# A change to a kernel

A Trainium2 kernel in raw Bass for eight cores. Each change is traced through the code before it is run; then its result is given, and at the end why.

## The inputs

From the reference program:

~~~python
kernel_name = 'mk_prb_d1_jaxref_r8_ec6bf3'
_drawn_inputs = setup_inputs
def setup_inputs(seed: int=0):
    np.random.seed(seed)
    _w = jnp.asarray
    def _L0_attn_setup():
        import jax, jax.numpy as jnp
        import numpy as np
        import math
        EMB = 128
        HEADS = 16
        B, S = (2, 256)
        key = jax.random.key(seed)
        k_x, k_wq, k_bq, k_wu, k_bu = jax.random.split(key, 5)
        lim = 1.0 / math.sqrt(EMB)
        x = jax.random.normal(k_x, (B, S, EMB), dtype=jnp.float32)
        wq = jax.random.uniform(k_wq, (EMB, EMB), jnp.float32, -lim, lim)
        bq = jax.random.uniform(k_bq, (EMB,), jnp.float32, -lim, lim)
        wu = jax.random.uniform(k_wu, (EMB, EMB), jnp.float32, -lim, lim)
        bu = jax.random.uniform(k_bu, (EMB,), jnp.float32, -lim, lim)
        return {'x': x, 'wq': wq, 'bq': bq, 'wu': wu, 'bu': bu}
    _L0_attn_in = _L0_attn_setup()
    def _L0_ffn_setup():
        import jax, jax.numpy as jnp
        import numpy as np
        D_IN, D_HID = (128, 512)
        def _ternary(key, shape):
            return jax.random.randint(key, shape, -1, 2).astype(jnp.float32)
        def _tlin(x, w, s):
            return jnp.einsum('bsi,oi->bso', x, w) * s
        key = jax.random.key(seed)
        ks = jax.random.split(key, 12)
        inv = lambda fan: 1.0 / np.sqrt(fan).astype(np.float32)
        return {'x': jax.random.normal(ks[0], (4, 256, D_IN), dtype=jnp.float32), 'w1_w': _ternary(ks[1], (D_HID, D_IN)), 'w1_s': jax.random.uniform(ks[2], (D_HID,), dtype=jnp.float32) * inv(D_IN), 'w2_w': _ternary(ks[3], (D_HID, D_IN)), 'w2_s': jax.random.uniform(ks[4], (D_HID,), dtype=jnp.float32) * inv(D_IN), 'h1_w': _ternary(ks[5], (D_HID, D_HID)), 'h1_s': jax.random.uniform(ks[6], (D_HID,), dtype=jnp.float32) * inv(D_HID), 'h2_w': _ternary(ks[7], (D_HID, D_HID)), 'h2_s': jax.random.uniform(ks[8], (D_HID,), dtype=jnp.float32) * inv(D_HID), 'w3_w': _ternary(ks[9], (D_IN, D_HID)), 'w3_s': jax.random.uniform(ks[10], (D_IN,), dtype=jnp.float32) * inv(D_HID)}
    _L0_ffn_in = _L0_ffn_setup()
    _d = {'L0_attn_x': _L0_attn_in['x'], 'L0_attn_wq': _L0_attn_in['wq'], 'L0_attn_bq': _L0_attn_in['bq'], 'L0_attn_wu': _L0_attn_in['wu'], 'L0_attn_bu': _L0_attn_in['bu'], 'L0_ffn_w1_w': _L0_ffn_in['w1_w'], 'L0_ffn_w1_s': _L0_ffn_in['w1_s'], 'L0_ffn_w2_w': _L0_ffn_in['w2_w'], 'L0_ffn_w2_s': _L0_ffn_in['w2_s'], 'L0_ffn_h1_w': _L0_ffn_in['h1_w'], 'L0_ffn_h1_s': _L0_ffn_in['h1_s'], 'L0_ffn_h2_w': _L0_ffn_in['h2_w'], 'L0_ffn_h2_s': _L0_ffn_in['h2_s'], 'L0_ffn_w3_w': _L0_ffn_in['w3_w'], 'L0_ffn_w3_s': _L0_ffn_in['w3_s']}
    _x0 = _d['L0_attn_x']
    _d['L0_attn_x'] = jax.random.normal(jax.random.fold_in(jax.random.key(seed), 1), (32, 256, 128), dtype=_x0.dtype)
    del _x0
    return _d
def setup_inputs(seed=0):
    import zlib
    import numpy as np
    out = dict(_drawn_inputs(seed))
    spreads = {}
    factors = {}
    for name, (base, spread) in spreads.items():
        noise = np.random.default_rng([zlib.crc32(name.encode()), seed]).standard_normal(out[name].shape)
        drawn = base * np.exp(spread * noise) if base else spread * noise
        out[name] = jnp.asarray(drawn.astype(out[name].dtype))
    for name, factor in factors.items():
        out[name] = (out[name] * factor).astype(out[name].dtype)
    return out
~~~

## The kernel

This version passes the check below. Parts that the changes do not touch are left out, as marked.

~~~python
from contextlib import ExitStack
import numpy as np
import concourse.bass as bass
from concourse import mybir
from concourse.alu_op_type import AluOpType as ALU
F32 = mybir.dt.float32
F32R = mybir.dt.float32r
I32 = mybir.dt.int32
I16 = mybir.dt.int16
ACT = mybir.ActivationFunctionType
AX = mybir.AxisListType
CORES = 8
BATCH, SEQ, EMB, HID = 32, 256, 128, 512
TOKENS = BATCH * SEQ // CORES
P = 128
HEADS = 16
HD = EMB // HEADS
NJ = EMB // HD
POS = SEQ
BLOCK_TOK = SEQ // NJ
EPS = 1e-5
SCORE_SCALE = 1.0 / float(np.sqrt(EMB))
TT = 512
TILES = TOKENS // TT
SUB = TT // P
SUBS = TOKENS // P
KB = HID // P
QUAD = 32
QUADS = P // QUAD
HALVES = QUAD // BLOCK_TOK
# ... lines 31 to 36 stand in the diff
W3 = H2 + KB * HID
WCOLS = W3 + KB * P
SECTIONS = (UP, H1), (H1, H2), (H2, W3), (W3, WCOLS)
LOADS = (UP, UP + 2 * P), (UP + 2 * P, UP + 4 * P), (UP + 4 * P, H1), (H1, H2), (H2, W3), (W3, WCOLS)
UP_LOAD = 0, 1, 2, 2
SCALES, BIAS_U = 0, 4 * KB + 1
IDENT = BIAS_U + 1
SMALL_A = IDENT + P
# ... lines 45 to 52 stand in the diff
UP_SLOTS = 3
SCORE_SLOTS = 3
WARM_UPS = 12
RING = 4
STORES = (0, 2), (2, 4), (4, 6), (6, 7), (7, 8)
def fast(nc, io, mem, sem, general):
    bank = mem["bank"]
    x_nat, xn_nat, xn_hi, xn_lo, xn_full = mem["rows"][:, 0], mem["rows"][:, 1], mem["xn_hi"], mem["xn_lo"], mem["xn_full"]
# ... lines 61 to 67 stand in the diff
    y_sum, scales = mem["y_sum"], mem["scales"]
    hidden_in = (up_hi, up_lo), (mid_hi, mid_lo)
    hidden_out = (mid_hi, mid_lo), (up_hi, up_lo)
# ... lines 71 to 77 stand in the diff
        return bank[:, 2 * (k % UP_SLOTS):2 * (k % UP_SLOTS) + 2]
    def hidden_bank(n):
        return bank[:, (4 + n) % 6]
    def score_slot(i):
        first = 2 * ((i + 1) % SCORE_SLOTS)
# ... lines 83 to 90 stand in the diff
        if s >= SUBS - 3:
            return bank[:, s - (SUBS - 3), 0:P]
        return sub_bank(s)[:, 2 * P:3 * P]
    with nc.Block() as block:
        @block.sync
        def _(sp):
            x = io["x"].rearrange("p (u s e) -> u p s e", u=TILES, s=SUB)
            def load_raw(n):
                first, end = LOADS[n]
                sp.dma_start(raw[:, first:end], io["weights"][:, first:end]).then_inc(sem[f"raw_loaded{n}"], 16)
            def move_turned(s):
                sp.wait_ge(sem["turned"], 2 * (s + 1))
                if s < 2:
                    sp.wait_ge(sem["up_done"], UNITS)
                elif s < RING:
# ... lines 106 to 113 stand in the diff
                else:
                    sp.wait_ge(sem["attention_added"], end)
                sp.dma_start(io["out"][:, first * P:end * P], y_sum[:, first * P:end * P]).then_inc(sem["y_stored"], 16)
            sp.dma_start(x_nat[:, 0], x[0]).then_inc(sem["x_loaded0"], 16)
            sp.dma_start(mem["small"][:, 0:SMALL_A], io["small"][:, 0:SMALL_A]).then_inc(sem["small_a_loaded"], 16)
            sp.dma_start(x_nat[:, 1], x[1]).then_inc(sem["x_loaded1"], 16)
# ... lines 120 to 122 left out
            sp.wait_ge(sem["x_loaded0"], 16)
            load_raw(3)
            sp.dma_start(mem["small"][:, SMALL_A:SMALL], io["small"][:, SMALL_A:SMALL]).then_inc(sem["small_b_loaded"], 16)
# ... lines 126 to 131 stand in the diff
                store(first, end)
            general["sync"](sp)
# ... lines 134 to 140 stand in the diff
                nc.gpsimd.tensor_tensor(mem["rstd"][:, u], mem["var_eps"][:, u], mem["minus_half"][:], ALU.pow).then_inc(sem["rstd_ready"], 1)
            def round_up_weights(b):
                pool.wait_ge(sem[f"raw_loaded{UP_LOAD[b]}"], 16)
                at = UP + 2 * b * P
                nc.gpsimd.tensor_copy(w_hi[:, at:at + 2 * P], raw[:, at:at + 2 * P]).then_inc(sem["up_rounded"], 1)
            def round_weights(n):
# ... lines 147 to 153 stand in the diff
            def square_norms(u):
                pool.wait_ge(sem["q_added"], u + 1)
                q = q_full[:, u].rearrange("p s e -> p (s e)")
                nc.gpsimd.tensor_tensor(q_square[:, u], q, q, ALU.mult).then_inc(sem["squared"], 1)
                heads = q_square[:, u].rearrange("p (n d) -> p n d", d=HD)
                for step, half in enumerate((HD // 2, HD // 4, HD // 8)):
                    pool.wait_ge(sem["squared"], 4 * u + step + 1)
                    to = heads[:, :, 0:half] if half > 1 else mem["norms"][:, u * SUB * NJ:(u + 1) * SUB * NJ].unsqueeze(2)
                    nc.gpsimd.tensor_tensor(to, heads[:, :, 0:half], heads[:, :, half:2 * half], ALU.add).then_inc(sem["squared"], 1)
            def q_low(u):
                pool.wait_ge(sem["q_high_done"], u + 1)
                parts = q_parts[:, u].rearrange("p s j c d -> p (s j) c d")
                nc.gpsimd.tensor_tensor(parts[:, :, 1], q_full[:, u].rearrange("p s (j d) -> p (s j) d", d=HD), parts[:, :, 0].bitcast(F32),
                                        ALU.subtract).then_inc(sem["q_low_done"], 1)
            def gated_high(k):
                pool.wait_ge(sem["gated"], k + 1)
                nc.gpsimd.tensor_copy(up_hi[:, k // KB, k % KB], hf[:, k]).then_inc(sem["gated_high_pool"], 1)
            def gated_low(k):
# ... lines 172 to 177 stand in the diff
            round_up_weights(2)
            round_up_weights(3)
# ... lines 180 to 184 left out
            square_norms(0)
# ... lines 186 to 191 stand in the diff
            dve.memset(mid_lo[:, 0, 0].bitcast(F32), 0.0).then_inc(sem["zeros_set"], 1)
            dve.memset(mem["ones_row"][:], 1.0).then_inc(sem["ones_ready"], 1)
            def statistics(u):
                dve.wait_ge(sem[f"x_loaded{u}"], 16)
                for s in range(SUB):
                    nc.vector.bn_stats(out=mem["stats"][:, u, s], in_=x_nat[:, u, s]).then_inc(sem["stats_done"], 1)
            def variance(u):
                dve.wait_ge(sem["stats_done"], SUB * (u + 1))
                for s in range(SUB):
                    nc.vector.bn_aggr(out=mem["moments"][:, u, s], in_=mem["stats"][:, u, s]).then_inc(sem["moments_done"], 1)
                dve.wait_ge(sem["moments_done"], SUB * (u + 1))
                nc.vector.tensor_scalar(mem["var_eps"][:, u], mem["moments"][:, u, :, 1], EPS, None, ALU.add).then_inc(sem["var_ready"], 1)
            def centre(s):
                dve.wait_ge(sem["moments_done"], s + 1)
                nc.vector.tensor_scalar(xn_nat[:, 0, s], x_nat[:, 0, s], mem["moments"][:, 0, s, 0:1], None, ALU.subtract).then_inc(sem["centred"], 1)
            def scale(s):
                dve.wait_ge(sem["rstd_ready"], 1)
                dve.wait_ge(sem["centred"], s + 1)
                nc.vector.tensor_scalar(xn_nat[:, 0, s], xn_nat[:, 0, s], mem["rstd"][:, 0, s:s + 1], None, ALU.mult).then_inc(sem["scaled"], 1)
            def normalise(u):
                dve.wait_ge(sem["moments_done"], SUB * (u + 1))
                dve.wait_ge(sem["rstd_ready"], u + 1)
                for s in range(SUB):
                    nc.vector.tensor_scalar(xn_nat[:, u, s], x_nat[:, u, s], mem["moments"][:, u, s, 0:1], mem["rstd"][:, u, s:s + 1],
                                            ALU.subtract, ALU.mult).then_inc(sem["normed"], 1)
            def xn_low(u):
                dve.wait_ge(sem["transposed"], u + 1)
                dve.wait_ge(sem["xn_hi_done"], u + 1)
                nc.vector.tensor_tensor(xn_lo[:, u], sub_bank(u), xn_hi[:, u].bitcast(F32), ALU.subtract).then_inc(sem["xn_lo_done"], 1)
# ... lines 221 to 223 left out
                                        mem["bias_q"].unsqueeze(1).broadcast_to([P, SUB, P]), ALU.add).then_inc(sem["q_added"], 1)
# ... lines 225 to 230 left out
                dve.wait_ge(sem["gated_high_done"], k - 1)
                high, low = up_hi[:, k // KB, k % KB], up_lo[:, k // KB, k % KB]
                nc.vector.tensor_tensor(low, hf[:, k], high.bitcast(F32), ALU.subtract).then_inc(sem["gated_low_done"], 1)
# ... lines 234 to 243 left out
            def judge_weights(n):
                first, end = SECTIONS[n]
# ... lines 246 to 255 left out
            def largest_norms():
                dve.wait_ge(sem["squared"], 4 * TILES)
                nc.vector.tensor_reduce(out=mem["largest"][:, 0:1], in_=mem["norms"][:], axis=AX.X, op=ALU.max).then_inc(sem["largest_done"], 1)
            def peak_score():
                dve.wait_ge(sem["largest_flipped"], 1)
# ... lines 261 to 272 stand in the diff
                dve.wait_ge(sem["flag_steps"], 2)
# ... lines 274 to 276 left out
                nc.vector.tensor_scalar(mem["flag"][:], parts[:, 1:2], -1.0, None, ALU.not_equal).then_inc(sem["flag_ready"], 1)
            def turn(s):
                src = q_parts[:, s // SUB, s % SUB].bitcast(F32)
                dve.wait_ge(sem["q_low_done"], s // SUB + 1)
                if s < 2:
# ... lines 282 to 300 stand in the diff
                by_head = o_tok[:, s % 2].rearrange("p (j v) -> p j v", v=QUAD)
                dve.wait_ge(sem["o_turned"], s + 1)
                nc.vector.reciprocal(o_inv[:, s % 2], by_head[:, :, HD]).then_inc(sem["o_inverted"], 1)
                dve.wait_ge(sem["o_inverted"], s + 1)
                if s >= 2:
                    dve.wait_ge(sem["o_flipped"], s - 1)
                nc.vector.tensor_tensor(o_nat[:, s % 2].rearrange("p (j d) -> p j d", d=HD), by_head[:, :, 0:HD],
                                        o_inv[:, s % 2].unsqueeze(2).broadcast_to([P, NJ, HD]), ALU.mult).then_inc(sem["o_normed"], 1)
            def features_out(s):
                dve.wait_ge(sem["o_flipped"], s + 1)
                if s >= 2:
                    dve.wait_ge(sem["projected"], s - 1)
                nc.vector.tensor_copy(o_feat[:, 0, (s % 2) * P:(s % 2 + 1) * P], flip_area(s)).then_inc(sem["o_copied"], 1)
            def add_attention(s):
                dve.wait_ge(sem["projected"], s + 1)
                dve.wait_ge(sem["ff_added"], s // SUB + 1)
                to = y_sum[:, s * P:(s + 1) * P]
                nc.vector.scalar_tensor_tensor(out=to, in0=project_area(s), scalar=mem["bias_u"], in1=to, op0=ALU.add, op1=ALU.add
                                               ).then_inc(sem["attention_added"], 1)
            def add_feed_forward(u):
                dve.wait_ge(sem["down_done"], u + 1)
                dve.wait_ge(sem["xT_loaded"], 16)
                to = y_sum[:, u * TT:(u + 1) * TT]
# ... lines 324 to 344 left out
            for n in range(2 * UNITS):
# ... lines 346 to 364 left out
                if n == 11:
# ... lines 366 to 375 stand in the diff
            turn(3)
            add_feed_forward(1)
# ... lines 378 to 392 stand in the diff
        @block.scalar
# ... lines 394 to 402 stand in the diff
                nc.scalar.activation(xn_nat[:, 0, s], xn_nat[:, 0, s], ACT.Identity, scale=mem["rstd"][:, 0, s:s + 1]).then_inc(sem["scaled_act"], 1)
            def round_up_weights(b):
                act.wait_ge(sem[f"raw_loaded{UP_LOAD[b]}"], 16)
                at = UP + 2 * b * P
                nc.scalar.activation(w_hi[:, at:at + 2 * P], raw[:, at:at + 2 * P], ACT.Identity).then_inc(sem["up_rounded_act"], 1)
            def xn_high(u):
                act.wait_ge(sem["transposed"], u + 1)
                nc.scalar.activation(xn_hi[:, u], sub_bank(u), ACT.Identity).then_inc(sem["xn_hi_done"], 1)
            def xn_whole(u):
                act.wait_ge(sem["xn_lo_done"], u + 1)
                nc.scalar.activation(xn_full[:, u], sub_bank(u), ACT.Identity).then_inc(sem["xn_full_done"], 1)
# ... lines 414 to 420 left out
                nc.scalar.activation(up_hi[:, k // KB, k % KB], hf[:, k], ACT.Identity).then_inc(sem["gated_high_done"], 1)
            def q_high(u):
                act.wait_ge(sem["q_added"], u + 1)
# ... lines 424 to 438 left out
                act.wait_ge(sem["scores_done"], 2 * n + half + 1)
# ... lines 440 to 442 left out
                    act.wait_ge(sem["pv_done"], n - E_RING + 1)
# ... lines 444 to 446 left out
                act.wait_ge(sem["o_flipped"], s + 1)
                act.wait_ge(sem["projected"], s - 1)
                nc.scalar.activation(o_feat[:, 0, (s % 2) * P:(s % 2 + 1) * P], flip_area(s), ACT.Identity).then_inc(sem["tail_copied"], 1)
            def last_sums(s):
                act.wait_ge(sem["projected"], s + 1)
# ... lines 452 to 456 left out
            act.wait_ge(sem["ones_ready"], 1)
# ... lines 458 to 473 left out
            for n in range(2 * UNITS):
                gelu(n)
                if n < 2 * UNITS - 1:
# ... lines 477 to 479 left out
                if n == 3:
# ... lines 481 to 488 stand in the diff
                for half in range(2):
                    exponents(n, half)
            general["scalar"](act, last_blocks)
        @block.tensor
        def _(pe):
            def warm_up(times, to):
                for _ in range(times):
                    nc.tensor.matmul(to, zeros[:, 0:P], zeros, start=True, stop=True)
            def flip_inputs(u):
                for s in range(SUB) if u else (0, 2, 1, 3):
                    if u:
                        pe.wait_ge(sem["normed"], s + 1)
                    elif s < SUB // 2:
                        pe.wait_ge(sem["scaled"], s + 1)
                    else:
                        pe.wait_ge(sem["scaled_act"], s - SUB // 2 + 1)
                    last = nc.tensor.transpose(sub_bank(u)[:, s * P:(s + 1) * P], xn_nat[:, u, s], mem["ident"])
                last.then_inc(sem["transposed"], 1)
            def q_product(u):
                if u == 0:
                    pe.wait_ge(sem["small_b_loaded"], 16)
                pe.wait_ge(sem["xn_full_done"], u + 1)
                pe.wait_ge(sem["xn_hi_done"], u + 1)
                pe.wait_ge(sem["xn_lo_done"], u + 1)
                for s in range(SUB):
                    last = nc.tensor.matmul(sub_bank(u)[:, s * P:(s + 1) * P], xn_full[:, u, s * P:(s + 1) * P], mem["wq"], start=True, stop=True)
                last.then_inc(sem["q_product"], 1)
            def up(k):
                u, b = divmod(k, KB)
                if u == 0 and b == 1:
                    pe.wait_ge(sem["up_rounded_act"], 1)
                elif u == 0:
                    pe.wait_ge(sem["up_rounded"], max(b, 1))
                if b == 0:
                    pe.wait_ge(sem["xn_hi_done"], u + 1)
                if k >= UP_SLOTS:
                    pe.wait_ge(sem["gated"], k - UP_SLOTS + 1)
                for n, a in enumerate((xn_hi, xn_lo)):
                    if b == 0 and n == 1:
                        pe.wait_ge(sem["xn_lo_done"], u + 1)
                    for half in range(2):
                        at = UP + (2 * b + half) * P
                        last = nc.tensor.matmul(up_slot(k)[:, half], w_hi[:, at:at + P], a[:, u], start=(n == 0), stop=(n == 1))
                last.then_inc(sem["up_done"], 1)
            def hidden(n):
# ... lines 534 to 536 left out
                at = (H1, H2)[layer] + b * P
# ... lines 538 to 541 left out
                for i in range(KB):
                    if k == 0:
                        pe.wait_ge(sem["w_rounded"], layer * KB + i + 1)
                    if b == 0:
# ... lines 546 to 548 left out
                            pe.wait_ge(sem["gated_low_pool"], i + 1)
                        else:
                            pe.wait_ge(sem["gated_low_done"], u * KB + i - 1)
                    for part, h in enumerate((high, low)):
                        last = nc.tensor.matmul(hidden_bank(n), w_hi[:, at + i * HID:at + i * HID + P], h[:, u, i], start=(i == 0 and part == 0),
                                                stop=(i == KB - 1 and part == 1))
                last.then_inc(sem["hidden_done"], 1)
            def down(u):
                if u == 0:
                    pe.wait_ge(sem["w_rounded"], 2 * KB + 1)
# ... lines 559 to 565 stand in the diff
                        last = nc.tensor.matmul(sub_bank(u), w_hi[:, W3 + i * P:W3 + (i + 1) * P], h[:, u, i], start=(i == 0 and part == 0),
                                                stop=(i == KB - 1 and part == 1))
                last.then_inc(sem["down_done"], 1)
            def flip_largest():
                pe.wait_ge(sem["largest_done"], 1)
                pe.wait_ge(sem["q_added"], 1)
                nc.tensor.transpose(flip_area(0)[0:1], mem["largest"][:, 0:1], mem["ident"]).then_inc(sem["largest_flipped"], 1)
            def spread_peak():
                pe.wait_ge(sem["peak_done"], 1)
                pe.wait_ge(sem["ones_ready"], 1)
                nc.tensor.matmul(project_area(0)[:, 0:1], mem["ones_row"][:], mem["peak"][:, 0:1], start=True, stop=True).then_inc(sem["peak_spread"], 1)
            def flip_worst():
# ... lines 578 to 597 stand in the diff
                    pe.wait_ge(sem[f"moved{s % RING}"], 16 * (s // RING + 1))
                last = {}
                for c in range(CHUNKS):
# ... lines 601 to 614 stand in the diff
                        pe.wait_ge(sem["o_copied"], s - 1)
                    else:
                        pe.wait_ge(sem["attention_added"], s - 1)
                for c in range(CHUNKS):
# ... lines 619 to 625 stand in the diff
                pe.wait_ge(sem["o_normed"], s + 1)
                nc.tensor.transpose(flip_area(s), o_nat[:, s % 2], mem["ident"]).then_inc(sem["o_flipped"], 1)
            def project(s):
# ... lines 629 to 636 stand in the diff
                pe.wait_ge(sem["ff_added"], TILES)
                nc.tensor.matmul(project_area(s), mem["ident"], y_sum[:, s * P:(s + 1) * P], start=True, stop=False)
            def project_onto_sums(s):
                pe.wait_ge(sem["tail_copied"], s - (SUBS - 2) + 1)
                nc.tensor.matmul(project_area(s), mem["wu"], o_feat[:, 0, (s % 2) * P:(s % 2 + 1) * P], start=False, stop=True).then_inc(sem["projected"], 1)
# ... lines 642 to 654 left out
            for n in range(2 * UNITS - 1):
# ... lines 656 to 659 left out
                    q_product(1)
                if n == 10:
# ... lines 662 to 671 stand in the diff
            pe.wait_ge(sem["low_done"], 14)
            scores(0, (1,))
# ... lines 674 to 676 left out
            pe.wait_ge(sem["exp_done"], 1)
            scores(1, (1,))
            down(1)
            for n in range(2, GROUPS):
                s, h = divmod(n, HALVES)
                if n == GROUPS - 2:
                    ahead = pe.mark_branch_hint_location()
                pe.wait_ge(sem["exp_done"], 2 * n - 1)
# ... lines 685 to 691 stand in the diff
            project(SUBS - 3)
            weighted_values(GROUPS - 2)
            weighted_values(GROUPS - 1)
            flag = general["flagged"](pe)
            flip_outputs(SUBS - 2)
            old_sums(SUBS - 2)
            old_sums(SUBS - 1)
            general["tensor"](pe, flag, ahead, last_blocks)
def general_programs(nc, io, mem, sem):
    ring, pair, misc = mem["bank"][:, 0:4], mem["bank"][:, 4:6], mem["bank"][:, 6:8]
    xn, scales, y_sum = mem["xn_full"], mem["scales"], mem["y_sum"]
    raw = mem["raw"]
# ... lines 704 to 710 stand in the diff
    blocks = [(s, h, g) for s in range(SUBS) for h in range(HALVES) for g in range(QUADS)]
    per_sub = HALVES * QUADS
# ... lines 713 to 715 left out
    def flagged(engine):
        engine.wait_ge(sem["flag_ready"], 1)
        return engine.value_load(mem["flag"][0:1, 0:1])
    def sync(sp):
        flag = flagged(sp)
# ... lines 721 to 726 left out
    def gpsimd(pool):
        flag = flagged(pool)
        pool.wait_ge(sem["pv_done"], GROUPS)
        with pool.If(flag != 0):
            pool.memset(values, 1.0).then_inc(s_("ones_set"), 1)
    def tensor(pe, flag, ahead, last_blocks):
        def up(k, u, b):
            if k >= 1:
                pe.wait_ge(s_("gated"), k)
            for half in range(2):
                at = UP + (2 * b + half) * P
                last = nc.tensor.matmul(ring[:, half], raw[:, at:at + P], xn[:, u], start=True, stop=True)
            last.then_inc(s_("up_done"), 1)
        def hidden(n, layer, u, b):
# ... lines 741 to 744 left out
            h, at = ((hidden_a, H1), (hidden_b, H2))[layer]
            for i in range(KB):
                last = nc.tensor.matmul(ring[:, 0], raw[:, at + i * HID + b * P:at + i * HID + (b + 1) * P], h[:, u, i],
# ... lines 748 to 792 left out
            nc.tensor.matmul(ring[:, 3, 0:P], mem["wu"], o_feat, start=True, stop=True).then_inc(s_("projected"), 1)
        pe.br_eq(flag, 0, on_true="tensor_last", on_false="tensor_general").branch_hint(ahead)
# ... lines 795 to 812 left out
        flag = flagged(act)
        act.br_eq(flag, 0, on_true="scalar_last", on_false="scalar_general")
# ... lines 815 to 835 left out
    def vector(dve, flag, ahead):
# ... lines 837 to 857 left out
            nc.vector.tensor_copy(values[:, :, 0:HD], ring[:, 2, 0:CHUNKS * HD].rearrange("p (c d) -> p c d", d=HD)).then_inc(s_("v_out"), 1)
            dve.wait_ge(s_("scores_done"), n + 1)
            nc.vector.tensor_reduce(out=mem["row_max"][:], in_=ring[:, 0].rearrange("p (c k) -> p c k", c=CHUNKS), axis=AX.X, op=ALU.max
                                    ).then_inc(s_("max_done"), 1)
            dve.wait_ge(s_("max_done"), n + 1)
            nc.vector.tensor_scalar(mem["row_shift"][:], mem["row_max"][:], -SCORE_SCALE, None, ALU.mult).then_inc(s_("shift_ready"), 1)
            dve.wait_ge(s_("flipped"), n + 1)
            nc.vector.tensor_copy(key_probs.rearrange("p c q -> p (c q)"), ring[:, 1]).then_inc(s_("probs_out"), 1)
        def outputs(s):
# ... lines 867 to 875 left out
            nc.vector.tensor_copy(o_feat, misc[:, 1, 0:P]).then_inc(s_("o_copied"), 1)
            dve.wait_ge(s_("projected"), s + 1)
            dve.wait_ge(s_("ff_added"), TILES)
            to = y_sum[:, s * P:(s + 1) * P]
            nc.vector.scalar_tensor_tensor(out=to, in0=ring[:, 3, 0:P], scalar=mem["bias_u"], in1=to, op0=ALU.add, op1=ALU.add
                                           ).then_inc(s_("attention_added"), 1)
        dve.br_eq(flag, 0, on_true="vector_end", on_false="vector_general").branch_hint(ahead)
        with nc.body("vector_general", valid_engines=[dve.engine]):
# ... lines 884 to 887 left out
            for s in range(SUBS):
# ... lines 889 to 892 left out
            dve.br("vector_end")
# ... lines 894 to 903 stand in the diff
    "max_done shift_ready exp_done flipped probs_out pv_done o_turned o_inverted o_normed o_flipped o_copied projected attention_added").split()]
INPUTS = ("x", "xT", "weights", "small")
def build(nc, arrays):
    io = {n: nc.dram_tensor(f"in_{n}", arrays[f"in_{n}"].shape, F32, kind="ExternalInput").ap() for n in INPUTS}
    io["out"] = nc.dram_tensor("out_T", (EMB, TOKENS), F32, kind="ExternalOutput").ap()
    with ExitStack() as keep:
        mem = {}
        def sbuf(stack, name, shape, dtype=F32):
            mem[name] = stack.enter_context(nc.sbuf_tensor(name, shape, dtype))
        def psum(stack, name, shape):
            mem[name] = stack.enter_context(nc.psum_tensor(name, shape, F32))
        for name, shape, dtype in (
                ("small", [P, SMALL], F32), ("y_sum", [P, TOKENS], F32),
                ("xn_full", [P, TILES, TT], F32), ("q_full", [P, TILES, SUB, P], F32),
# ... lines 918 to 937 stand in the diff
            fast(nc, io, mem, sem, general_programs(nc, io, mem, sem))
def kernel(L0_attn_x, L0_attn_wq, L0_attn_bq, L0_attn_wu, L0_attn_bu, L0_ffn_w1_w, L0_ffn_w1_s, L0_ffn_w2_w, L0_ffn_w2_s,
# ... lines 940 to 942 left out
    def laid(a):
        return np.ascontiguousarray(np.asarray(a))
    def inputs_down(w):
# ... lines 946 to 960 stand in the diff
    nc = bacc.Bacc("TRN2", target_bir_lowering=False, num_devices=1)
    build(nc, arrays[0])
    result = run_bass_kernel_spmd(nc, arrays, core_ids=list(range(CORES)))
    return laid(np.concatenate([r["out_T"].T for r in result.results])).reshape(BATCH, SEQ, EMB)
~~~

## The check

Each version is built for the chip and then run in the instruction-level simulator with its race detector on. The run must end, and the outputs must be finite and agree with the reference within bounds. A version can fail by a data race, a semaphore race, a deadlock, NaN or inf, wrong values, a read of memory that it has not written, or a refusal by the build. The simulator fills memory that was never written with NaN and refuses most reads of bytes that still belong to an earlier tile.

## Change 1, to the kernel above

~~~diff
--- before.py
+++ after.py
@@ -31,6 +31,8 @@
 PARTS = QUAD // HD
 CHUNKS = POS // P
 GROUPS = SUBS * HALVES
+PAIRS = NJ // CHUNKS
+PAIR = CHUNKS * HD
 UP = 0
 H1 = UP + 2 * HID
 H2 = H1 + KB * HID
@@ -45,8 +47,7 @@
 WQ = SMALL_A
 BIAS_Q = WQ + P
 WU = BIAS_Q + P
-PICK = WU + P
-SMALL = PICK + QUADS * HD
+SMALL = WU + P
 LARGEST_EXPONENT = 60.0
 E_RING = 3
 UNITS = TILES * KB
@@ -61,7 +62,8 @@
     raw, w_hi = mem["raw"], mem["w_hi"]
     hf, silu_out = mem["hf"], mem["probs"][:, E_RING - 1].rearrange("p h g n -> p (h g) n")
     up_hi, up_lo, mid_hi, mid_lo = mem["up_hi"], mem["up_lo"], mem["mid_hi"], mem["mid_lo"]
-    q_full, v_aug, probs = mem["q_full"], mem["v_aug"], mem["probs"]
+    q_full, probs = mem["q_full"], mem["probs"]
+    v_aug = hf[:].rearrange("p k t -> p (k t)").rearrange("p (s n f) -> p s n f", s=SUBS, n=P // BLOCK_TOK)
     q_square = mem["o_feat"]
     q_parts, turned = mem["q_parts"], mem["rows"][:].rearrange("p n u s e -> p n u (s e)")
     o_tok, o_inv, o_nat, o_feat = mem["o_tok"], mem["o_inv"], mem["o_nat"], mem["o_feat"]
@@ -71,7 +73,7 @@
     zeros = mid_lo[:, 0, 0]
     moved_slots = xn_hi[:], xn_lo[:], mid_hi[:, :, 0], mid_hi[:, :, 1]
     def keys(s):
-        return moved_slots[s % RING][:, 0].rearrange("p (h n) -> p h n", h=HALVES)
+        return moved_slots[s % RING][:, 0].rearrange("p (h c n) -> p h c n", h=HALVES, c=CHUNKS)
     def queries(s):
         return moved_slots[s % RING][:, 1].rearrange("p (h n) -> p h n", h=HALVES)
     def up_slot(k):
@@ -83,8 +85,8 @@
         return bank[:, first:first + 2]
     def sub_bank(s):
         return bank[:, 6 + s % 2]
-    def values_area(s):
-        return sub_bank(s)[:, 0:P]
+    def weighted(s, h, c, g):
+        return v_aug[:, s, g * HALVES + h].rearrange("p (a b d) -> p b a d", b=CHUNKS, d=HD)[:, c]
     def flip_area(s):
         return sub_bank(s)[:, P:2 * P]
     def project_area(s):
@@ -106,8 +108,17 @@
                     sp.wait_ge(sem["hidden_done"], 2 * UNITS)
                 else:
                     sp.wait_ge(sem["scores_done"], 2 * HALVES * (s - RING + 1))
-                    sp.wait_ge(sem["v_done"], s - RING + 1)
                 sp.dma_start(moved_slots[s % RING].bitcast(F32), turned[:, s % 2]).then_inc(sem[f"moved{s % RING}"], 16)
+            def move_values(u):
+                sp.wait_ge(sem["q_added"], u + 1)
+                if u == 0:
+                    sp.wait_ge(sem["gated_high_done"], UNITS - 2)
+                    sp.wait_ge(sem["gated_low_done"], UNITS - 2)
+                    sp.wait_ge(sem["gated_low_pool"], 2)
+                for s in range(u * SUB, (u + 1) * SUB):
+                    for n in range(P // BLOCK_TOK):
+                        sp.dma_start(v_aug[:, s, n, 0:PAIR], q_full[n * BLOCK_TOK:(n + 1) * BLOCK_TOK, u, s % SUB].rearrange("t (m e) -> t m e", m=PAIRS)
+                                     ).then_inc(sem[f"v_moved{s}"], 16)
             def store(first, end):
                 if end > SUBS - 2:
                     sp.wait_ge(sem["tail_added"], end - (SUBS - 2))
@@ -126,6 +137,8 @@
             sp.dma_start(y_sum[:], io["xT"]).then_inc(sem["xT_loaded"], 16)
             load_raw(4)
             load_raw(5)
+            for u in range(TILES):
+                move_values(u)
             for s in range(SUBS):
                 move_turned(s)
             for first, end in STORES:
@@ -134,7 +147,6 @@
         @block.gpsimd
         def _(pool):
             pool.memset(mem["minus_half"][:], -0.5).then_inc(sem["const_set"], 1)
-            pool.memset(v_aug[:], 1.0).then_inc(sem["ones_set"], 1)
             pool.wait_ge(sem["const_set"], 1)
             def power(u):
                 pool.wait_ge(sem["var_ready"], u + 1)
@@ -147,7 +159,7 @@
                 first, end = SECTIONS[n]
                 pool.wait_ge(sem[f"raw_loaded{n + 2}"], 16)
                 for at in range(first, end, HID):
-                    if n == 1 and at == first + 2 * HID:
+                    if n == 1 and at == first + 3 * HID:
                         gated_high(1)
                         gated_low(1)
                     nc.gpsimd.tensor_copy(w_hi[:, at:at + HID], raw[:, at:at + HID]).then_inc(sem["w_rounded"], 1)
@@ -172,6 +184,11 @@
                 pool.wait_ge(sem["gated_high_pool"], k + 1)
                 high, low = up_hi[:, k // KB, k % KB], up_lo[:, k // KB, k % KB]
                 nc.gpsimd.tensor_tensor(low, hf[:, k], high.bitcast(F32), ALU.subtract).then_inc(sem["gated_low_pool"], 1)
+            def set_ones():
+                pool.wait_ge(sem["gated_high_done"], UNITS - 2)
+                pool.wait_ge(sem["gated_low_done"], UNITS - 2)
+                pool.wait_ge(sem["gated_low_pool"], 2)
+                pool.memset(v_aug[:, :, :, PAIR:], 1.0).then_inc(sem["ones_set"], 1)
             power(0)
             round_up_weights(0)
             power(1)
@@ -186,6 +203,7 @@
             q_low(1)
             square_norms(1)
             round_weights(3)
+            set_ones()
             general["gpsimd"](pool)
         @block.vector
         def _(dve):
@@ -261,12 +279,10 @@
                 nc.vector.tensor_reduce(out=mem["peak"][:, 0:1], in_=flip_area(0)[0:1], axis=AX.X, op=ALU.max).then_inc(sem["peak_done"], 1)
             def shift():
                 dve.wait_ge(sem["peak_spread"], 1)
-                dve.wait_ge(sem["v_done"], 1)
                 nc.vector.tensor_scalar(mem["shift"][:], project_area(0)[:, 0:1], -SCORE_SCALE, None, ALU.mult).then_inc(sem["shift_ready"], 1)
             def raise_flag():
                 parts = mem["flag_parts"]
                 dve.wait_ge(sem["worst_flipped"], 1)
-                dve.wait_ge(sem["v_done"], 2)
                 dve.wait_ge(sem["peak_done"], 1)
                 nc.vector.tensor_reduce(out=mem["peak"][:, 1:2], in_=flip_area(1)[0:1], axis=AX.X, op=ALU.max).then_inc(sem["flag_steps"], 1)
                 nc.vector.tensor_scalar(parts[:, 0:1], mem["peak"][:, 0:1], LARGEST_EXPONENT / SCORE_SCALE, None, ALU.is_le).then_inc(sem["flag_steps"], 1)
@@ -282,19 +298,10 @@
                     dve.wait_ge(sem["transposed"], TILES)
                 else:
                     dve.wait_ge(sem[f"moved{(s - 2) % RING}"], 16 * ((s - 2) // RING + 1))
-                nc.vector.transpose(turned[:, s % 2, 0].rearrange("p (h j t) -> p j h t", h=HALVES, j=NJ),
+                nc.vector.transpose(turned[:, s % 2, 0].rearrange("p (h c t m) -> p m c h t", h=HALVES, c=CHUNKS, m=PAIRS),
                                     src.rearrange("p j c d -> p j (c d)").unsqueeze(2).broadcast_to([P, NJ, 2, 2 * HD])).then_inc(sem["turned"], 1)
                 nc.vector.transpose(turned[:, s % 2, 1].rearrange("p (h j t) -> p j h t", h=HALVES, j=NJ),
                                     src.unsqueeze(3).broadcast_to([P, NJ, 2, 2, HD])).then_inc(sem["turned"], 1)
-            def values_out(s):
-                dve.wait_ge(sem["v_done"], s + 1)
-                if s == 0:
-                    dve.wait_ge(sem["ones_set"], 1)
-                if s >= 2:
-                    dve.wait_ge(sem["pv_done"], HALVES * (s - 1))
-                    dve.wait_ge(sem["o_flipped"], s - 1)
-                nc.vector.tensor_copy(v_aug[:, s % 2].rearrange("p h c g v -> p (h c g) v")[:, :, 0:HD],
-                                      values_area(s).rearrange("p (n d) -> p n d", d=HD)).then_inc(sem["v_out"], 1)
             def turn_outputs(s):
                 dve.wait_ge(sem["pv_done"], HALVES * (s + 1))
                 nc.vector.transpose(o_tok[:, s % 2], sub_bank(s)).then_inc(sem["o_turned"], 1)
@@ -366,10 +373,8 @@
                     peak_score()
                 if n == 13:
                     shift()
-                    values_out(0)
                 if n == 14:
                     raise_flag()
-                    values_out(1)
                 hidden_low(n)
             turn(2)
             add_feed_forward(0)
@@ -378,15 +383,12 @@
             for s in range(SUBS - 2):
                 turn_outputs(s)
                 if s == SUBS - 3:
-                    features_out(s)
-                values_out(s + 2)
-                if s < SUBS - 3:
-                    features_out(s)
+                    ahead = dve.mark_branch_hint_location()
+                    flag = general["flagged"](dve)
+                features_out(s)
                 if s + RING < SUBS:
                     turn(s + RING)
                 add_attention(s)
-            ahead = dve.mark_branch_hint_location()
-            flag = general["flagged"](dve)
             turn_outputs(SUBS - 2)
             turn_outputs(SUBS - 1)
             general["vector"](dve, flag, ahead)
@@ -394,9 +396,6 @@
         def _(act):
             def load_table(function):
                 nc.scalar.activation(mem["table_row"][:], mem["ones_row"][0:1, 0:1], function).then_inc(sem["tables_loaded"], 1)
-            def round_pick():
-                act.wait_ge(sem["small_b_loaded"], 16)
-                nc.scalar.activation(mem["pick"][:], mem["small"][:, PICK:PICK + QUADS * HD], ACT.Identity).then_inc(sem["pick_ready"], 1)
             def scale(s):
                 act.wait_ge(sem["rstd_ready"], 1)
                 act.wait_ge(sem["centred"], s + 1)
@@ -481,8 +480,6 @@
                     q_high(0)
                 if n == 4:
                     q_high(1)
-                if n == 6:
-                    round_pick()
             act.wait_ge(sem["tables_loaded"], 2)
             load_table(ACT.Exp)
             for n in range(GROUPS):
@@ -559,7 +556,6 @@
                     pe.wait_ge(sem["shift_ready"], 1)
                 else:
                     pe.wait_ge(sem["flag_ready"], 1)
-                pe.wait_ge(sem["v_out"], u + 1)
                 for i in range(KB):
                     pe.wait_ge(sem["low_done"], UNITS + u * KB + i + 1)
                     for part, h in enumerate((up_hi, up_lo)):
@@ -578,20 +574,6 @@
                 pe.wait_ge(sem["worst_ready"], 1)
                 pe.wait_ge(sem["q_added"], 2)
                 nc.tensor.transpose(flip_area(1)[0:1], mem["largest"][:, 1:2], mem["ident"]).then_inc(sem["worst_flipped"], 1)
-            def values(s):
-                pe.wait_ge(sem[f"moved{s % RING}"], 16 * (s // RING + 1))
-                if s == 0:
-                    pe.wait_ge(sem["pick_ready"], 1)
-                if s < 2:
-                    pe.wait_ge(sem["q_added"], s + 1)
-                    pe.wait_ge(sem["peak_done"], 1)
-                else:
-                    pe.wait_ge(sem["o_turned"], s - 1)
-                for piece in range(HALVES * CHUNKS):
-                    h, c = divmod(piece, CHUNKS)
-                    last = nc.tensor.matmul(values_area(s)[:, piece * QUADS * HD:(piece + 1) * QUADS * HD], keys(s)[:, h, c * P:(c + 1) * P],
-                                            mem["pick"][:], start=True, stop=True)
-                last.then_inc(sem["v_done"], 1)
             def scores(n, halves):
                 s, h = divmod(n, HALVES)
                 if h == 0:
@@ -601,14 +583,16 @@
                     for g in range(2 * halves[0], 2 * halves[-1] + 2):
                         rows = slice(g * QUAD, (g + 1) * QUAD)
                         to = score_slot(2 * n + g // 2)[:, g % 2, c * POS:(c + 1) * POS]
-                        last = nc.tensor.matmul(to, keys(s)[rows, h, c * P:(c + 1) * P], queries(s)[rows, h], start=True, stop=True)
+                        last = nc.tensor.matmul(to, keys(s)[rows, h, c], queries(s)[rows, h], start=True, stop=True)
                         if c == CHUNKS - 1 and g % 2 == 1:
                             last.then_inc(sem["scores_done"], 1)
             def weighted_values(n):
                 s, h = divmod(n, HALVES)
                 pe.wait_ge(sem["exp_done"], 2 * n + 2)
                 if h == 0:
-                    pe.wait_ge(sem["v_out"], s + 1)
+                    pe.wait_ge(sem[f"v_moved{s}"], 16 * (P // BLOCK_TOK))
+                    if s == 0:
+                        pe.wait_ge(sem["ones_set"], 1)
                     if s < 2:
                         pe.wait_ge(sem["ff_added"], s + 1)
                     elif s == SUBS - 1:
@@ -619,7 +603,7 @@
                     for g in range(QUADS):
                         rows = slice(g * QUAD, (g + 1) * QUAD)
                         out = sub_bank(s)[rows].rearrange("p (j t) -> p j t", j=NJ)[:, :, h * BLOCK_TOK:(h + 1) * BLOCK_TOK]
-                        last = nc.tensor.matmul(out, v_aug[:, s % 2, h, c, g], probs[:, n % E_RING, g // 2, g % 2, c * POS:(c + 1) * POS],
+                        last = nc.tensor.matmul(out, weighted(s, h, c, g), probs[:, n % E_RING, g // 2, g % 2, c * POS:(c + 1) * POS],
                                                 start=(c == 0), stop=(c == CHUNKS - 1))
                 last.then_inc(sem["pv_done"], 1)
             def flip_outputs(s):
@@ -629,8 +613,6 @@
                 pe.wait_ge(sem["o_copied"], s + 1)
                 if s == SUBS - 3:
                     pe.wait_ge(sem["exp_done"], 2 * GROUPS - 2)
-                else:
-                    pe.wait_ge(sem["v_out"], s + 3)
                 nc.tensor.matmul(project_area(s), mem["wu"], o_feat[:, 0, (s % 2) * P:(s % 2 + 1) * P], start=True, stop=True).then_inc(sem["projected"], 1)
             def old_sums(s):
                 pe.wait_ge(sem["exp_done"], 2 * GROUPS)
@@ -662,10 +644,8 @@
                     flip_largest()
                 if n == 12:
                     spread_peak()
-                    values(0)
                 if n == 13:
                     flip_worst()
-                    values(1)
             pe.wait_ge(sem["low_done"], 12)
             scores(0, (0,))
             hidden(2 * UNITS - 1)
@@ -685,7 +665,6 @@
                 scores(n, (0, 1))
                 weighted_values(n - 2)
                 if h == 0 and s >= 2:
-                    values(s)
                     flip_outputs(s - 2)
                 if h == 1 and 2 <= s < SUBS - 1:
                     project(s - 2)
@@ -704,7 +683,7 @@
     hidden_a = mem["hf"][:].rearrange("p (u b) t -> p u b t", u=TILES)
     hidden_b = mem["probs"][:, 0:TILES].rearrange("p u i j t -> p u (i j) t")
     gate_out = mem["probs"][:, E_RING - 1, 0, 0]
-    heads, values = mem["rows"][:, 0, 0].rearrange("p s e -> p (s e)").rearrange("p (h n) -> p h n", h=HALVES), mem["v_aug"][:, 0, 0, :, 0]
+    heads, values = mem["rows"][:, 0, 0].rearrange("p s e -> p (s e)").rearrange("p (h n) -> p h n", h=HALVES), mem["values"][:]
     row_probs, key_probs = (mem["probs"][:, 0, 0, half].rearrange("p (c k) -> p c k", c=CHUNKS) for half in range(2))
     o_tok, o_inv, o_nat, o_feat = mem["o_tok"][:, 0], mem["o_inv"][:, 0], mem["o_nat"][:, 0], mem["o_feat"][:, 0, 0:P]
     units = [(u, b) for u in range(TILES) for b in range(KB)]
@@ -894,10 +873,10 @@
         nc.switch_bb("vector_end")
     return {"sync": sync, "gpsimd": gpsimd, "tensor": tensor, "scalar": scalar, "vector": vector, "flagged": flagged}
 SEMS = ("x_loaded0 x_loaded1 small_a_loaded small_b_loaded raw_loaded0 raw_loaded1 raw_loaded2 raw_loaded3 raw_loaded4 raw_loaded5 xT_loaded y_stored zeros_set tables_loaded const_set "
-        "var_ready centred scaled scaled_act ones_ready pick_ready stats_done moments_done rstd_ready normed transposed xn_hi_done xn_full_done xn_lo_done up_rounded up_rounded_act w_rounded "
+        "var_ready centred scaled scaled_act ones_ready stats_done moments_done rstd_ready normed transposed xn_hi_done xn_full_done xn_lo_done up_rounded up_rounded_act w_rounded "
         "q_product q_added q_high_done q_low_done turned moved0 moved1 moved2 moved3 ones_set squared largest_done largest_flipped peak_done peak_spread shift_ready "
         "weights_judged up_done silu_done gated gated_high_done gated_high_pool gated_low_done gated_low_pool hidden_done gelu_done high_done last_high_done low_done down_done ff_added "
-        "v_done v_out scores_done exp_done pv_done o_turned o_inverted o_normed o_flipped o_copied projected attention_added tail_copied tail_added "
+        "v_moved0 v_moved1 v_moved2 v_moved3 v_moved4 v_moved5 v_moved6 v_moved7 scores_done exp_done pv_done o_turned o_inverted o_normed o_flipped o_copied projected attention_added tail_copied tail_added "
         "worst_ready worst_flipped flag_steps flag_ready").split()
 GENERAL_SEMS = [f"general_{n}" for n in (
     "xT_loaded stored up_done silu_done gated hidden_done gelu_done down_done ff_added heads_turned v_done v_out ones_set scores_done "
@@ -918,20 +897,20 @@
                 ("ones_row", [1, P], F32), ("peak", [1, 2], F32), ("largest", [P, 2], F32), ("flag", [1, 1], I32)):
             sbuf(keep, name, shape, dtype)
         for name, first, end in (("scales", SCALES, BIAS_U), ("bias_u", BIAS_U, IDENT), ("ident", IDENT, SMALL_A), ("wq", WQ, BIAS_Q),
-                                 ("bias_q", BIAS_Q, WU), ("wu", WU, PICK)):
+                                 ("bias_q", BIAS_Q, WU), ("wu", WU, SMALL)):
             mem[name] = mem["small"][:, first:end]
         sem = {n: keep.enter_context(nc.semaphore(n)) for n in SEMS + GENERAL_SEMS}
         psum(keep, "bank", [P, 8, TT])
         with ExitStack() as own:
             for name, shape, dtype in (
                     ("rows", [P, 2, TILES, SUB, P], F32), ("xn_hi", [P, TILES, TT], F32R), ("xn_lo", [P, TILES, TT], F32R),
-                    ("w_hi", [P, WCOLS], F32R), ("pick", [P, QUADS * HD], F32R), ("flag_parts", [1, 2], F32), ("row_max", [P, CHUNKS], F32), ("row_shift", [P, CHUNKS], F32), ("table_row", [1, 1], F32),
+                    ("w_hi", [P, WCOLS], F32R), ("flag_parts", [1, 2], F32), ("row_max", [P, CHUNKS], F32), ("row_shift", [P, CHUNKS], F32), ("table_row", [1, 1], F32),
                     ("stats", [P, TILES, SUB, 6], F32), ("moments", [P, TILES, SUB, 2], F32), ("rstd", [P, TILES, SUB], F32), ("var_eps", [P, TILES, SUB], F32), ("minus_half", [P, SUB], F32),
                     ("raw", [P, WCOLS], F32), ("low_bits", [P, len(SECTIONS)], F32),
                     ("hf", [P, 8, TT], F32),
                     ("up_hi", [P, TILES, KB, TT], F32R), ("up_lo", [P, TILES, KB, TT], F32R), ("mid_hi", [P, TILES, KB, TT], F32R), ("mid_lo", [P, TILES, KB, TT], F32R),
                     ("norms", [P, SUBS * NJ], F32), ("shift", [P, 1], F32),
-                    ("q_parts", [P, TILES, SUB, NJ, 2, HD], F32R), ("v_aug", [P, 2, HALVES, CHUNKS, QUADS, QUAD], F32),
+                    ("q_parts", [P, TILES, SUB, NJ, 2, HD], F32R), ("values", [P, CHUNKS, QUAD], F32),
                     ("probs", [P, E_RING, 2, 2, CHUNKS * POS], F32), ("o_tok", [P, 2, TT], F32), ("o_inv", [P, 2, NJ], F32), ("o_nat", [P, 2, P], F32),
                     ("o_feat", [P, TILES, TT], F32)):
                 sbuf(own, name, shape, dtype)
@@ -946,15 +925,10 @@
         return np.asarray(w).T.reshape(-1, P, w.shape[0]).transpose(1, 0, 2).reshape(P, -1)
     def columns(v):
         return np.asarray(v).reshape(-1, P).T
-    pick = np.zeros((QUADS, PARTS, HD, QUADS, HD), np.float32)
-    for g in range(QUADS):
-        for d in range(HD):
-            pick[g, 0:2, d, g, d] = 1
     up_pairs = np.stack([inputs_down(w).reshape(P, KB, P) for w in (L0_ffn_w1_w, L0_ffn_w2_w)], axis=2).reshape(P, -1)
     weights = laid(np.concatenate([up_pairs] + [inputs_down(w) for w in (L0_ffn_h1_w, L0_ffn_h2_w, L0_ffn_w3_w)], axis=1))
     small = [columns(v) for v in (L0_ffn_w1_s, L0_ffn_w2_s, L0_ffn_h1_s, L0_ffn_h2_s, L0_ffn_w3_s, L0_attn_bu)]
-    small += [np.eye(P, dtype=np.float32), np.asarray(L0_attn_wq).T, np.tile(np.asarray(L0_attn_bq), (P, 1)), np.asarray(L0_attn_wu).T,
-              pick.reshape(P, QUADS * HD)]
+    small += [np.eye(P, dtype=np.float32), np.asarray(L0_attn_wq).T, np.tile(np.asarray(L0_attn_bq), (P, 1)), np.asarray(L0_attn_wu).T]
     small = laid(np.concatenate(small, axis=1))
     x = laid(L0_attn_x).reshape(CORES, TOKENS, EMB)
     arrays = [{"in_x": laid(mine.reshape(SUBS, P, EMB).transpose(1, 0, 2).reshape(P, SUBS * EMB)), "in_xT": laid(mine.T), "in_weights": weights, "in_small": small} for mine in x]
~~~

### Trace

1. Hunks, in order.
- Constants: `PAIRS = NJ // CHUNKS` is 8 and `PAIR = CHUNKS * HD` is 16. `PICK` goes and `SMALL` shrinks.
- `v_aug` becomes a view of `hf`. `keys` gains a chunk dimension, `values_area` goes, and `weighted` is new.
- Sync: `move_turned` loses its `v_done` wait. `move_values` adds 64 DMAs on `v_moved0..7`.
- Pool: the ones memset moves to `set_ones` near the end, and `gated_high(1)`/`gated_low(1)` run one weight block later.
- Vector: the `v_done` waits and `values_out` go, the key transpose has a new output order, and the flag load moves earlier.
- Scalar: `round_pick` goes.
- Tensor: `values` goes, along with the `v_out` waits in `down`, `project` and `weighted_values`. New waits are `v_moved{s}` and `ones_set`.
- General path: `values` is its own buffer. Semaphores, allocations and host inputs follow.

2. Shape of the alias. `hf` is `[P, 8, TT]`, 4096 floats per partition. Split as s=8, n=128/16=8, that leaves f=64. Values fill 0:16 and ones fill 16:64. `weighted` splits 64 as a=4, b=2, d=8, so chunk c takes a*16 + c*8 + d. With a=0 it gives eight values, and a=1..3 give 24 ones, 32 columns in all. `by_head[:, :, HD]` reads column 8, which is a=1, d=0, a one. The denominator is right.

3. Do key order and value order agree? The source block is `q_full[n*16:(n+1)*16]`, viewed `[16, 8, 16]`, and it goes to 128 partitions. Partition t*8+m gets columns m*16..m*16+15, so c picks j=2m+c. The key transpose writes `(h c t m)`, column h*256 + c*128 + t*8 + m, while the walk `m c` over the output meets the input's j = 2m+c. `keys(s)[:, h, c]` is therefore 128 keys at t*8+m. For m=0, c=1, t=0, the key is head part 1 of token 0, and the value row at partition 0, chunk 1 is q columns 8..15, also part 1. For t=15, m=7, c=1, both give partition 127, j=15. They match.

4. Block index: the quadrant row g holds tokens 32g + 16h + t, so the block is 2g+h, and `weighted` takes `g * HALVES + h`. Queries keep their order, and the output layout stays `(j t)`.

5. Are the operands legal? The transpose output has four free dimensions (8, 2, 2, 16) besides partitions. The Trainium skill's SBUF page describes an operand as partition channels plus a 4-D element layout, so it fits. The query transpose already has a five-dimension input beside a four-dimension output, so the ranks of the two sides may differ there. The stationary operand `[P, 4, 8]` has two free dimensions with steps 16 and 1, inside one row, 32 columns for 32 output partitions. How the builder treats its rank is not printed. The DMA steps partitions only in dim 0 on both sides, and its element counts are 2048 and 2048. Whether the builder wants equal shape tuples is likewise not printed.

6. Does anything still use `hf` when `v_aug` is written? `gated_low(k)` on DVE waits `gated_high_done, k - 1`, so ACT's first is k=2, and `hidden` waits `gated_low_done` at i-1. ACT and DVE each cover k=2..7, six increments, and pool covers 0 and 1. `move_values(0)` waits 6, 6 and 2, the full totals. Pool's high read precedes its low through `gated_high_pool`. Every printed reader of `hf[:, k]` is covered. The body of `gelu` and most of `hidden_low` are left out, so whether they use `hf` is not visible.

7. `move_values(1)` adds `q_added` 2 and follows the first waits on the same queue. `set_ones` repeats the three waits before its memset, whose columns 16:64 are disjoint from the DMAs' 0:16. Ones and values need no mutual order.

8. Consumer side. Eight DMAs on each `v_moved{s}` total 128, and PE waits `16 * (P // BLOCK_TOK)` = 128. Sharing one semaphore is sound because only the full total is awaited. `ones_set` is awaited at s=0, and later groups follow on the same queue.

9. Can sync stall? Its new waits need up-phase work and q, neither of which needs `moved0`. DVE's `turn(2)` and `turn(3)` need `moved0` and `moved1`, which need `up_done` 8 and turns 0 and 1. `moved2` needs `hidden_done` 16, and the printed PE order issues all of `hidden` before `weighted_values`. No cycle appears.

10. Pool's later `gated_high(1)`: blocks H1+0, +512 and +1024 raise `w_rounded` by three, needing only `raw_loaded3`. Then `gated` 2 is awaited. `hidden(0)` at i=1 wants the pool count 2, merely later. PE's `up` does not depend on this, so `gated` 2 arrives.

11. Removed PSUM waits. In `shift`, DVE reads bank 6 after `peak_spread`. PE's next bank 6 write is `down(0)`, behind `shift_ready`. In `raise_flag`, bank 7 is next written by `down(1)`, behind `flag_ready`. `scores(0, ...)` uses banks 2 to 5. `down` no longer meets a `values_out` read, because none exists.

12. Bank 6/7 in the steady loop. At n=2s, PE writes group 2s-2, sub s-1, behind `attention_added` s-2, which is `add_attention(s-3)`, the last DVE read of that bank. `flip_outputs(s-2)` waits `o_normed`, after the transpose read. `project(s-2)` waits `o_copied`, after the feature read. The old `v_out` wait guarded only the deleted copy. For s=7 the wait is `o_copied` 6, with project 5 moved to a low bank, as before.

13. Key slots: `move_turned(4)` waits `scores_done` 4, both halves of both groups of sub 0. `values` was the only other reader of the slot and is gone. `turned` reuse still waits `moved`.

14. Flag load: DVE itself raised `flag_ready`, and the register is used after two more `turn_outputs`. In the general path, `mem["values"]` has the old slice's shape `[P, 2, 32]`. DVE reaches it only after `pv_done` 16, so `hf` is free there. ACT no longer waits `small_b_loaded`, but its printed work reads none of that half. SBUF shrinks by over 3 KiB, and semaphores reach about 115.

15. Weighing: index algebra, semaphore totals and bank guards all close. The riskiest new access is the DMA into `hf`, closed for the printed readers by `sp.wait_ge(sem["gated_low_done"], UNITS - 2)` and its two companions. Residual risk lies in an unseen `gelu` use of `hf` and in builder shape checks. The forecast is a pass.

Verdict before the run: it passes the check (chance of passing: 80 in 100).

### Result

The version was refused by the build.

~~~text
AssertionError: matmul: the stationary operand (lhsT) lowers to [[4096, 128], [16, 4], [1, 8]], which must be a [K, M] pattern with exactly one free dimension (got 3 dims including the partition dim); slice or rearrange lhsT so its free dims merge (the compiler back end: "RHS AP can only have one free dimension")
  line 917, in build: fast(nc, io, mem, sem, general_programs(nc, io, mem, sem))
  line 489, in fast: @block.tensor
  line 666, in _: weighted_values(n - 2)
  line 606, in weighted_values: last = nc.tensor.matmul(out, weighted(s, h, c, g), probs[:, n % E_RING, g // 2, g % 2, c * POS:(c + 1) * POS],
~~~

## Trying a fix

The build refuses the first matmul of `weighted_values`. Its stationary operand lowers to 128 partitions of step 4096, then `[16, 4]` and `[1, 8]`, but only one free dimension is allowed. Step 5 described this pattern and left its rank open. `weighted` brings it about: each block of 64 floats holds chunk 0 in 0:8, chunk 1 in 8:16 and ones in 16:64, and `(a b d)` takes four runs of 8 at step 16. For chunk 0 the step after column 7 is 9, so 32 columns cannot merge. Slicing 0:32 instead would put a value of chunk 1 in column 8, the denominator. The repair stores each chunk as 8 values followed by 24 ones in 32 contiguous columns. That layout must change in the view, the value DMAs and the ones memset. The printed key operand has one free dimension.

~~~diff
--- before.py
+++ after.py
@@ -33,5 +33,4 @@
 GROUPS = SUBS * HALVES
 PAIRS = NJ // CHUNKS
-PAIR = CHUNKS * HD
 UP = 0
 H1 = UP + 2 * HID
@@ -64,5 +63,5 @@
     up_hi, up_lo, mid_hi, mid_lo = mem["up_hi"], mem["up_lo"], mem["mid_hi"], mem["mid_lo"]
     q_full, probs = mem["q_full"], mem["probs"]
-    v_aug = hf[:].rearrange("p k t -> p (k t)").rearrange("p (s n f) -> p s n f", s=SUBS, n=P // BLOCK_TOK)
+    v_aug = hf[:].rearrange("p k t -> p (k t)").rearrange("p (s n v) -> p s n v", s=SUBS, v=QUAD)
     q_square = mem["o_feat"]
     q_parts, turned = mem["q_parts"], mem["rows"][:].rearrange("p n u s e -> p n u (s e)")
@@ -87,5 +86,5 @@
         return bank[:, 6 + s % 2]
     def weighted(s, h, c, g):
-        return v_aug[:, s, g * HALVES + h].rearrange("p (a b d) -> p b a d", b=CHUNKS, d=HD)[:, c]
+        return v_aug[:, s, (g * HALVES + h) * CHUNKS + c]
     def flip_area(s):
         return sub_bank(s)[:, P:2 * P]
@@ -118,6 +117,7 @@
                 for s in range(u * SUB, (u + 1) * SUB):
                     for n in range(P // BLOCK_TOK):
-                        sp.dma_start(v_aug[:, s, n, 0:PAIR], q_full[n * BLOCK_TOK:(n + 1) * BLOCK_TOK, u, s % SUB].rearrange("t (m e) -> t m e", m=PAIRS)
-                                     ).then_inc(sem[f"v_moved{s}"], 16)
+                        for c in range(CHUNKS):
+                            heads = q_full[n * BLOCK_TOK:(n + 1) * BLOCK_TOK, u, s % SUB].rearrange("t (m c d) -> t c m d", c=CHUNKS, d=HD)
+                            sp.dma_start(v_aug[:, s, n * CHUNKS + c, 0:HD], heads[:, c]).then_inc(sem[f"v_moved{s}"], 16)
             def store(first, end):
                 if end > SUBS - 2:
@@ -189,5 +189,5 @@
                 pool.wait_ge(sem["gated_low_done"], UNITS - 2)
                 pool.wait_ge(sem["gated_low_pool"], 2)
-                pool.memset(v_aug[:, :, :, PAIR:], 1.0).then_inc(sem["ones_set"], 1)
+                pool.memset(v_aug[:, :, :, HD:], 1.0).then_inc(sem["ones_set"], 1)
             power(0)
             round_up_weights(0)
@@ -591,5 +591,5 @@
                 pe.wait_ge(sem["exp_done"], 2 * n + 2)
                 if h == 0:
-                    pe.wait_ge(sem[f"v_moved{s}"], 16 * (P // BLOCK_TOK))
+                    pe.wait_ge(sem[f"v_moved{s}"], 16 * (P // BLOCK_TOK) * CHUNKS)
                     if s == 0:
                         pe.wait_ge(sem["ones_set"], 1)
~~~

`weighted` becomes 32 contiguous floats, one free dimension, with a one in column 8. The view still covers 8 * 16 * 32 = 4096 floats. Each chunk's DMA moves 16 * 8 * 8 = 1024 elements in key order; sixteen DMAs raise each `v_moved` to 256, which PE awaits in full. The source now keeps three dimensions that do not merge. The main risk is a left-out `gelu` or `hidden_low` that still uses `hf` when the DMAs write it. Chance of passing: 66 in 100.

The patched version passed the check.

The run confirms that the build accepts the new operand and that `hf` holds the values without a race or wrong numbers in the simulator; the patched version was not run on a chip. The patch cures the fault and keeps the alias. It gives up the 16-float runs: 128 value DMAs of 8-float runs replace 64. The forecast's risk in `gelu` and `hidden_low` was a guess at left-out lines, and the check found nothing there.

## Why change 1 failed

The rule comes from the message: the free dimensions of this lhsT must merge into one, so here the outer step must equal the inner step times the inner count. A merge here needed an outer step of 8, but the other chunk's eight columns lie between. Before the change `v_aug[:, s % 2, h, c, g]` left a single contiguous dimension of 32, which protected this matmul.

On a chip. The build refuses this version, so no program exists and nothing reaches a chip.

The trace in hindsight. Step 5 went wrong. It derived `[P, 4, 8]` "with steps 16 and 1" and then closed with "How the builder treats its rank is not printed". "Inside one row, 32 columns" was taken as enough. Comparing 16 with 1 × 8 would have shown that the dimensions cannot merge, while the replaced operand had one free dimension; that loss of form on a matmul's weights was the open risk.

Step 5 also let through the key transpose, whose output walks m, c, h, t in four free dimensions. The patched version keeps that form and passed, so this reading held for the check. The DMA whose two sides have different shape tuples is not tested as it stood in a whole run, but the patched one, `[128, 8]` beside `[16, 8, 8]`, passed. Step 15 listed builder shape checks only as leftover risk and still forecast a pass.

To carry over. When a change regroups the columns read as a matmul's stationary operand, write out its step and count pairs and check that all free dimensions merge into one: each outer step must equal the inner step times the inner count.
